# A change to a kernel

A Trainium2 kernel in raw Bass. Each change is traced through the code before it is run; then its result is given, and at the end why.

## The inputs

The reference program's inputs, by name, type and shape:

~~~text
x: float32 [8, 256, 256]
ctx_1024: float32 [8, 256, 256]
L0_xattn_Wq: float32 [256, 256]
L0_xattn_bq: float32 [256]
L0_xattn_Wk: float32 [256, 256]
L0_xattn_bk: float32 [256]
L0_xattn_Wv: float32 [256, 256]
L0_xattn_bv: float32 [256]
L0_xattn_Wo: float32 [256, 256]
L0_xattn_bo: float32 [256]
L0_ffn_router_w1: float32 [256, 128]
L0_ffn_router_w2: float32 [128, 16]
L0_ffn_w1: float32 [16, 256, 512]
L0_ffn_w2: float32 [16, 256, 512]
L0_ffn_w3: float32 [16, 512, 256]
L1_xattn_Wq: float32 [1024, 256]
L1_xattn_bq: float32 [1024]
L1_xattn_Wk: float32 [1024, 256]
L1_xattn_bk: float32 [1024]
L1_xattn_Wv: float32 [1024, 256]
L1_xattn_bv: float32 [1024]
L1_xattn_Wo: float32 [256, 1024]
L1_ffn_router_w: float32 [8, 256]
L1_ffn_w1: float32 [256, 3072]
L1_ffn_w2: float32 [3072, 256]
L2_ffn_ln_gamma: float32 [256]
L2_ffn_ln_beta: float32 [256]
L2_ffn_fc1_q: int32 [256, 1024]
L2_ffn_fc1_scales: float32 [2, 1024]
L2_ffn_fc1_bias: float32 [1024]
L2_ffn_fc2_q: int32 [1024, 256]
L2_ffn_fc2_scales: float32 [8, 256]
L2_ffn_fc2_bias: float32 [256]
L3_xattn_in_proj_weight: float32 [768, 256]
L3_xattn_in_proj_bias: float32 [768]
L3_xattn_out_proj_weight: float32 [256, 256]
L3_xattn_out_proj_bias: float32 [256]
L3_ffn_weight: float32 [256, 256]
L3_ffn_bias: float32 [256]
~~~

## The kernel

This version passes the check below. Parts that the changes do not touch are left out, as marked.

~~~python
from contextlib import ExitStack
import concourse.bass as bass
from concourse import mybir
P = 128
F32 = mybir.dt.float32
F32R = mybir.dt.float32r
I32 = mybir.dt.int32
U32 = mybir.dt.uint32
ALU = mybir.AluOpType
ACT = mybir.ActivationFunctionType
AX = mybir.AxisListType
B, S, D = 8, 256, 256
# ... lines 13 to 24 left out
def norm_stats(nc, dve, src, sem, buf, tile0, n, count, at=0):
# ... lines 26 to 35 left out
def norm_rstd(nc, pool, chip, sem, buf, n, count, at=0):
    pool.wait_ge(sem["veps"], count + 1)
    nc.gpsimd.tensor_tensor(buf.rstd[:, at:at + n], buf.veps[:, at:at + n], chip.minus_half[:, 0:n], ALU.pow).then_inc(sem["rstd"], 1)
def norm_apply(nc, dve, src, sem, buf, tile0, n, count, out, sem_out, at=0):
# ... lines 40 to 65 left out
def head_attention(nc, chip, stage, w, prefetch):
    H, HD = 16, 64
    SCALE = HD ** -0.5
    E = H * HD
    NCH = E // P
    HPC = P // HD
# ... lines 72 to 91 left out
    def rows(h):
        return (slice(0, HD), slice(HD, P)) if h % 2 == 0 else (slice(HD, P), slice(0, HD))
# ... lines 94 to 100 left out
    with ExitStack() as ctx:
# ... lines 102 to 126 left out
        sem = stage_semaphores(nc, chip, stage,
                   "stats aggr veps rstd hn zeros proj0 proj1 out ctx ctx_hi ctx_lo hT_hi hT_lo k_hi k_lo "
                   "q_hi q_lo vb score nmax prob rinv probn T probT pv oT oT_lo Wo_hi Wo_lo xadd wload x x_rest "
# ... lines 130 to 135 left out
        def placed(f, what, i):
            return sem[f"{what}_placed{i}"], 16 * COPIES[what] * (f + 1)
# ... lines 138 to 148 left out
        def _(sp):
# ... lines 150 to 159 left out
            def place(f, what, i):
                sp.wait_ge(sem[what + "_lo"], f * NCH + (i + 1) * CPR)
                hi, lo = fresh[what]
                for half in range(2):
                    own, other = rows(half)
                    heads = slice(2 * CPR * i + half, 2 * CPR * (i + 1), 2)
                    copies = [(k_hi, own, hi), (k_hi, other, hi), (k_lo, own, lo)] if what == "k" else [(q2, own, hi), (q2, other, lo)]
                    for to, at, part in copies:
                        sp.dma_start(to[at, heads, :].bitcast(F32), part[own, :, :].bitcast(F32)).then_inc(placed(f, what, i)[0], 16)
            def places(b, more, part=None):
                for s in range(NU):
                    for name, f in rounds_at(s, b, more, delay=1):
                        if name != "hT" and name[0] != "v":
                            place(f, *name)
                    if s == LAG + 2 and part is not None:
                        prefetch.part(sp, sem["wload"], part)
# ... lines 176 to 178 left out
            for what in "kq":
                place(0, what, 0)
# ... lines 181 to 190 left out
        def _(pe):
# ... lines 192 to 201 left out
            def front(f, name):
# ... lines 203 to 216 left out
                elif name[0] == "v":
                    half, j = divmod(name[1], TB)
                    passes = [(c, wt, kc) for c, wt in ((ctx_hi, W_hi), (ctx_hi, W_lo), (ctx_lo, W_hi)) for kc in range(KC)]
                    for n, (c, wt, kc) in enumerate(passes):
                        last = nc.tensor.matmul(ps[:, :], c[:, kc, j * P:(j + 1) * P], wt[:, kc, half * BANK:(half + 1) * BANK],
                                                start=(n == 0), stop=(n == len(passes) - 1))
                else:
                    hi, lo = (ctx_hi, ctx_lo) if name[0] == "k" else (hT_hi, hT_lo)
                    passes = [(wt, x, kc) for wt, x in ((W_hi, hi), (W_hi, lo), (W_lo, hi)) for kc in range(KC)]
                    for o in range(CPR):
                        c = name[1] * CPR + o
                        for n, (wt, x, kc) in enumerate(passes):
# ... lines 229 to 231 left out
            def scores(b, u):
                c, hh, qt = unit(u)
                if qt == 0 and c % CPR == 0:
                    pe.wait_ge(*placed(b, "k", c // CPR))
                    pe.wait_ge(*placed(b, "q", c // CPR))
# ... lines 237 to 248 left out
                last.then_inc(sem["T"], 1)
            def weighted_values(b, c):
# ... lines 251 to 254 left out
                for kc in range(KC):
                    for i in range(2):
                        at = (2 * c + i) * HD
                        last = nc.tensor.matmul(ps_o[c % 2][i * HD:(i + 1) * HD, :], vb[:, kc, at:at + HD], probT[:, c % 2, kc, i, :],
                                                start=(kc == 0), stop=(kc == KC - 1))
                last.then_inc(sem["pv"], 1)
            def output(b):
# ... lines 262 to 267 left out
                for qt in range(TB):
                    for c in range(NCH):
                        passes = (oT_hi[:, c, qt, :], w.Wo_hi), (oT_hi[:, c, qt, :], w.Wo_lo), (oT_lo(c)[:, qt, :], w.Wo_hi)
                        for n, (o, wt) in enumerate(passes):
# ... lines 272 to 389 left out
        def _(act):
# ... lines 391 to 398 left out
            def high_part(what, f, c):
                act.wait_ge(*projected(f, (what, c // CPR)))
                k, o = rounds.index((what, c // CPR)) % NPB, c % CPR
                if o == 0:
                    if c > 0:
                        act.wait_ge(*placed(f, what, c // CPR - 1))
                    elif not first(f):
                        act.wait_ge(*placed(f - 1, what, NKQ - 1))
# ... lines 407 to 412 left out
                    for c in range(name[1] * CPR, (name[1] + 1) * CPR):
                        high_part(name[0], f, c)
            def exponentials(b, u):
                act.wait_ge(sem["nmax"], b * NU + u + 1)
                for i in range(2):
                    last = nc.scalar.activation(prob[:, u % NPROB, i, :], ps_score[u % NB][:, i, :], ACT.Exp,
                                                bias=nmax[:, u % NPROB, i:i + 1], accum_out=rsum[:, u % NPROB, i:i + 1])
                last.then_inc(sem["prob"], 1)
            def keep_probT(b, u):
                c, hh, qt = unit(u)
                act.wait_ge(sem["T"], b * NU + u + 1)
                if qt == 0:
                    after(act, sem["pv"], b * NCH + c - 1)
                nc.scalar.copy(probT[:, c % 2, :, :, qt * P:(qt + 1) * P], ps_T[u % 2][:, :, :, :]).then_inc(sem["probT"], 1)
            def keep_output(b, c):
                act.wait_ge(sem["pv"], b * NCH + c + 1)
                nc.scalar.activation(oT_hi[:, c, :, :], ps_o[c % 2][:, :].rearrange("p (q s) -> p q s", q=TB), ACT.Identity,
                                     bias=w.bv[:, c:c + 1]).then_inc(sem["oT"], 1)
            def batch(b, more):
                for s in range(NU):
                    for name, f in rounds_at(s, b, more, delay=1):
                        read_round(f, name)
                    if s >= LAG:
                        keep_probT(b, s - LAG)
                    elif not first(b):
                        keep_probT(b - 1, NU + s - LAG)
                    exponentials(b, s)
                    if s > LAG and (s - LAG) % TB == 0:
                        keep_output(b, (s - LAG) // TB - 1)
                    elif s <= LAG and (NU + s - LAG) % TB == 0 and not first(b):
                        keep_output(b - 1, (NU + s - LAG) // TB - 1)
                    if more and s == CTX_STEP:
                        context_high(b + 1)
            for h in range(2):
                own, other = rows(h)
                finite = chip.ident[other, :].unsqueeze(1).unsqueeze(1).to_broadcast([HD, NCH, KC, P])
                last = nc.scalar.activation(k_lo[other, :, :].rearrange("p (c h) (a b) -> p c h a b", h=2, b=P)[:, :, h, :, :], finite, ACT.Copy, scale=0.0)
            last.then_inc(sem["zeros"], 1)
            context_high(0)
            for name in early:
                read_round(0, name)
            batch(0, True)
            with act.Fori(1, B - 1) as b:
                batch(b, True)
            batch(B - 1, False)
            for u in range(NU - LAG, NU + 1):
                if u < NU:
                    keep_probT(B - 1, u)
                if u % TB == 0:
                    keep_output(B - 1, u // TB - 1)
        @block.gpsimd
        def _(pool):
            chip.sems.clear_last_stage(nc)
            norm_rstd(nc, pool, chip, sem, nb, TB, 0)
            nc.gpsimd.tensor_copy(w.Wo_hi, w.WoT).then_inc(sem["Wo_hi"], 1)
            norm_rstd(nc, pool, chip, sem, nb, TB, 1)
            pool.wait_ge(sem["Wo_hi"], 1)
            nc.gpsimd.tensor_tensor(w.Wo_lo, w.WoT, w.Wo_hi.bitcast(F32), ALU.subtract).then_inc(sem["Wo_lo"], 1)
            with pool.Fori(2, B) as f:
                norm_rstd(nc, pool, chip, sem, nb, TB, f)
def narrow_head_attention(nc, chip, stage, w, prefetch, late=(), x_rest=(), linear=None, out=None, start=()):
    H, HD = 16, 16
    SCALE = HD ** -0.5
    E = H * HD
    NCH = E // P
    NPAIR = H // 2
    NT = B * NPAIR
    PPU = 4
    NUNIT = NT // PPU
    UPB = NPAIR // PPU
    PPG = 2
    NG = NT // PPG
    GPB = NPAIR // PPG
    RING = 4
    NPT = 4
    NO = 4
    NV = 3
    NPROJ = 3
    LAG = 7
    HALF = 64
# ... lines 493 to 498 stand in the diff
        EVENTS += [(8 * f - 10, 0, "hT", f), (8 * f - 8, 0, "q", f), (8 * f - 6 if f != 0 else -12, 0, "k", f),
                   (8 * f - 2, 1, "v", f), (8 * f + 20, 3, "out", f)]
    for u in range(NUNIT):
        EVENTS += [(4 * u + 4, 2, "mT", u), (4 * u + LAG + 6, 2, "OT", u), (4 * u + LAG + 8, 2, "BT", u)]
    BLOCK, TOP, TINY = 32, 7.5, 1e-30
    NBLK = TB * D // BLOCK
    ROUND = 1.5 * 2.0 ** 23
    EXPONENT = 0x7F800000
    ITEMS = range(B + 1) if linear else ()
    def item_step(i, k=0):
        return 8 * (i - 1) + 22 + k + (2 if i == B - 1 and k >= 3 else 0)
    for i in ITEMS:
        EVENTS.append((item_step(i) + 13, 4, "XT", i))
        if i > 0:
            EVENTS.append((item_step(i) + 17, 4, "lin", i - 1))
    EVENTS.sort()
    LAST = EVENTS[-1][0] + 1
    BANK_OF = {(kind, n): i % NPROJ for i, (s, o, kind, n) in enumerate(EVENTS)}
    BEFORE = {(kind, n): EVENTS[i - NPROJ][2:] if i >= NPROJ else None for i, (s, o, kind, n) in enumerate(EVENTS)}
    def rounds_at(s):
        return [(kind, n) for at, o, kind, n in EVENTS if at == s]
    def group_at(s):
        n, odd = divmod(s - LAG - PPG, PPG)
        return n if not odd and 0 <= n < NG else None
    with ExitStack() as ctx:
        def sb(name, shape, dt=F32):
            return ctx.enter_context(nc.sbuf_tensor(f"{stage}_{name}", shape, dt))
        def pb(name, shape):
            return ctx.enter_context(nc.psum_tensor(f"{stage}_{name}", shape, F32))
        nb = norm_buffers(nc, ctx, stage, TB)
        hn = sb("hn", [P, TB, D])
        hT_hi, hT_lo = sb("hT_hi", [P, KC, S], F32R), sb("hT_lo", [P, KC, S], F32R)
        ctxT = sb("ctxT", [P, KC, S])
        ctx_hi, ctx_lo = sb("ctx_hi", [P, KC, S], F32R), sb("ctx_lo", [P, KC, S], F32R)
        W_hi = [sb(f"W{kind}_hi", [P, KC, E], F32R) for kind in "qkv"]
        weights = {kind: (W, hi, lo) for kind, W, hi, lo in zip("qkv", (w.WqT, w.WkT, w.WvT), W_hi, (w.Wq_lo, w.Wk_lo, w.Wv_lo))}
        k_hi, k_lo, q_hi, q_lo = (sb(n, [P, NCH, S], F32R) for n in ("k_hi", "k_lo", "q_hi", "q_lo"))
        qa, ka = (sb(n, [P, RING, PPU, S], F32R) for n in ("qa", "ka"))
        vb = sb("vb", [P, NV, TB, H, STRIP])
        row_of_ones = sb("row_of_ones", [K2 - K1, S], F32R)
        probT = sb("probT", [P, NPT, 2, KC, S])
        osb = sb("osb", [P, NO, S])
        on = sb("on", [P, 2, TB, P])
        oT = sb("oT", [P, NCH, TB, P])
        nmax = sb("nmax", [P, 2, TB, 2 * PPU])
        m_hi, m_lo = (sb(n, [2 * PPU, 2, S], F32R) for n in ("m_hi", "m_lo"))
        rinv = sb("rinv", [P, 2, 2 * TB * PPU])
        if linear:
            lb = norm_buffers(nc, ctx, stage + "_l", TB)
            amax, qscale, iscale = (sb(n, [P, NBLK]) for n in ("amax", "qscale", "iscale"))
            l_hn, v, grid, low, t_, up, rows_, WT, xT = (linear.work[:, n, :, :] for n in range(9))
        ps_s = [pb(f"s{i}", [P, TB, S]) for i in range(2)]
        ps_t = [pb(f"t{i}", [P, KC, S]) for i in range(2)]
        ps_o = pb("o", [P, S])
        ps_proj = [pb(f"proj{i}", [P, BANK]) for i in range(NPROJ)]
        sem = stage_semaphores(nc, chip, stage,
                               "stats aggr veps rstd hn ones bq W_hi W_lo ctx ctx_hi ctx_lo xbias wload late x_next x_rest "
                               "row_of_ones ka_ones x_first ident k_raw q_raw v_raw consts hTp qp kp vp mTp OTp BTp outp hT_hi hT_lo q_hi q_lo k_hi k_lo vb m_hi m_lo rinv on oT xadd "
                               "score nmax st exp pv osb qrow0 qrow1 qrow2 qrow3 krow0 krow1 krow2 krow3 mrow0 mrow1"
                               + (" l_stats l_aggr l_veps l_rstd l_hn amax qscale iscale v grid unit low big t_ up upp step rows_ "
                                  "XTp linp kept l_xbias l_xadd stored" if linear else ""))
        l_sem = {name: sem["l_" + name] for name in "stats aggr veps rstd hn".split()} if linear else None
        projected = {"hT": "hTp", "q": "qp", "k": "kp", "v": "vp", "mT": "mTp", "OT": "OTp", "BT": "BTp", "out": "outp", "XT": "XTp", "lin": "linp"}
        consumed = {"hT": "hT_lo", "q": "q_lo", "k": "k_lo", "v": "vb", "mT": "m_lo", "OT": "on", "BT": "oT", "out": "xadd", "XT": "kept", "lin": "l_xadd"}
        ROWS = 2 * 3 * 16
        def placed(kind, u):
            return sem[f"{kind}row{u % RING}"], ROWS * (u // RING + 1)
        def three(a_hi, a_lo, b_hi, b_lo):
            return [(a, b, kc) for a, b in ((a_hi, b_hi), (a_hi, b_lo), (a_lo, b_hi)) for kc in range(KC)]
        def bank(kind, n):
            return ps_proj[BANK_OF[kind, n]]
        block = ctx.enter_context(nc.Block())
        @block.sync
        def _(sp):
            def context(f):
# ... lines 574 to 585 stand in the diff
            def place_unit(u):
                if u >= RING:
                    sp.wait_ge(sem["st"], 2 * PPU * (u - RING + 1))
                place("q", u)
                place("k", u)
            context(0)
            for name, dst, src in start:
                sp.dma_start(dst, src).then_inc(sem[name], 16)
            sp.wait_ge(sem["row_of_ones"], 1)
            for i in range(2):
                sp.dma_start(ka[i * HALF + K1:i * HALF + K2, :, :, :].rearrange("r g p s -> r (g p) s").bitcast(F32),
# ... lines 597 to 604 stand in the diff
                if u % UPB == 0 and u // UPB + 1 < B:
                    context(u // UPB + 1)
            if linear:
                for n in range(B):
                    sp.wait_ge(sem["l_xadd"], n + 1)
                    for j in range(n * TB, (n + 1) * TB):
                        sp.dma_start(out[j * P:(j + 1) * P, :], chip.x[:, j, :]).then_inc(sem["stored"], 16)
                sp.wait_ge(sem["stored"], 16 * TILES)
        @block.tensor
        def _(pe):
            def project(kind, n):
                if BEFORE[kind, n] is not None:
                    was, m = BEFORE[kind, n]
                    pe.wait_ge(sem[consumed[was]], m + 1)
                ps = bank(kind, n)
                if kind == "hT":
                    if n == 0 and start:
                        pe.wait_ge(sem["ident"], 16)
                    pe.wait_ge(sem["hn"], n + 1)
                    for j in range(TB):
                        for kc in range(KC):
                            last = nc.tensor.transpose(ps[:, kc * S + j * P:kc * S + (j + 1) * P], hn[:, j, kc * P:(kc + 1) * P], chip.ident[:, :])
                elif kind in "qkv":
                    if n == 0:
                        pe.wait_ge(sem["W_lo"], "kqv".index(kind) + 1)
                    _, hi, lo = weights[kind]
                    if kind == "q":
                        pe.wait_ge(sem["hT_lo"], n + 1)
                    else:
                        pe.wait_ge(sem["ctx_lo"], n + 1)
                    h_hi, h_lo = (hT_hi, hT_lo) if kind == "q" else (ctx_hi, ctx_lo)
                    for o in range(2):
                        if kind == "v":
                            passes = [(h[:, kc, o * P:(o + 1) * P], W[:, kc, :]) for h, W, kc in three(h_hi, h_lo, hi, lo)]
                        else:
                            passes = [(W[:, kc, o * P:(o + 1) * P], h[:, kc, :]) for W, h, kc in three(hi, lo, h_hi, h_lo)]
                        for i, (lhsT, rhs) in enumerate(passes):
                            last = nc.tensor.matmul(ps[:, o * S:(o + 1) * S], lhsT, rhs, start=(i == 0), stop=(i == len(passes) - 1))
                elif kind == "mT":
                    pe.wait_ge(sem["nmax"], 2 * PPU * (n + 1))
                    for qt in range(TB):
                        last = nc.tensor.transpose(ps[0:2 * PPU, qt * P:(qt + 1) * P], nmax[:, n % 2, qt, :], chip.ident[:, :])
                elif kind == "OT":
                    pe.wait_ge(sem["osb"], 2 * (n + 1))
                    for qt in range(TB):
                        for g in range(2):
                            at = (qt * 2 + g) * P
                            last = nc.tensor.transpose(ps[:, at:at + P], osb[:, (2 * n + g) % NO, qt * P:(qt + 1) * P], chip.ident[:, :])
                elif kind == "BT":
                    pe.wait_ge(sem["on"], n + 1)
                    for qt in range(TB):
                        last = nc.tensor.transpose(ps[:, qt * P:(qt + 1) * P], on[:, n % 2, qt, :], chip.ident[:, :])
                elif kind == "XT":
                    pe.wait_ge(sem["rows_"], n + 1)
                    for kc in range(KC):
                        for j in range(TB):
                            last = nc.tensor.transpose(ps[:, kc * S + j * P:kc * S + (j + 1) * P], rows_[:, j, kc * P:(kc + 1) * P], chip.ident[:, :])
                elif kind == "lin":
                    pe.wait_ge(sem["kept"], n + 2)
                    for j in range(TB):
                        for kc in range(KC):
                            last = nc.tensor.matmul(ps[:, j * D:(j + 1) * D], xT[:, kc, j * P:(j + 1) * P], WT[:, kc, :], start=(kc == 0), stop=(kc == KC - 1))
                else:
                    if n == 0 and late:
                        pe.wait_ge(sem["late"], 16 * len(late))
                    pe.wait_ge(sem["oT"], NCH * (n + 1))
                    for qt in range(TB):
                        for c in range(NCH):
                            last = nc.tensor.matmul(ps[:, qt * D:(qt + 1) * D], oT[:, c, qt, :], w.WoT[:, c, :], start=(c == 0), stop=(c == NCH - 1))
                last.then_inc(sem[projected[kind]], 1)
            def scores_and_shifted(T, t, i):
                o = 1 - i
                now, behind = 0 <= T < NT, 0 <= t < NT
                if now:
                    u, j = divmod(T, PPU)
                    if i == 0 and j == 0:
                        pe.wait_ge(*placed("q", u))
                        pe.wait_ge(*placed("k", u))
                    if T > 0:
                        pe.wait_ge(sem["nmax"], 2 * (T - 1) + i + 1)
# ... lines 685 to 692 left out
                for half in range(2):
                    if now:
                        rows = slice(i * HALF, i * HALF + K1)
                        last_s = nc.tensor.matmul(ps_s[i][:, half, :], qa[rows, u % RING, j, half * P:(half + 1) * P], ka[rows, u % RING, j, :],
                                                  start=True, stop=True)
                    if behind:
                        rows = slice(o * HALF, o * HALF + K2)
                        last_t = nc.tensor.matmul(ps_t[o][:, half, :], ka[rows, v % RING, m, half * P:(half + 1) * P], qa[rows, v % RING, m, :],
# ... lines 701 to 725 left out
        def _(dve):
# ... lines 727 to 738 left out
            def low_part(kind, f):
                lo, hi, bias = (k_lo, k_hi, w.bk) if kind == "k" else (q_lo, q_hi, w.bq)
# ... lines 741 to 744 left out
                for c in range(NCH):
                    if f > 0:
                        dve.wait_ge(*placed(kind, UPB * (f - 1) + c))
# ... lines 748 to 753 left out
            def normalise(u):
                dve.wait_ge(sem["OTp"], u + 1)
                heads = bank("OT", u)[:, :].rearrange("p (n s) -> p n s", s=STRIP)
                nc.vector.reciprocal(rinv[:, u % 2, :], heads[:, :, HD]).then_inc(sem["rinv"], 1)
                after(dve, sem["BTp"], u - 1)
                dve.wait_ge(sem["rinv"], u + 1)
                nc.vector.tensor_tensor(on[:, u % 2, :, :].rearrange("p q (h d) -> p (q h) d", d=HD), heads[:, :, 0:HD],
                                        rinv[:, u % 2, :].unsqueeze(2).to_broadcast([P, 2 * TB * PPU, HD]), ALU.mult).then_inc(sem["on"], 1)
# ... lines 762 to 769 left out
                    dve.wait_ge(sem["xbias"], b + 1)
                dve.wait_ge(sem["outp"], b + 1)
                xt = chip.x[:, b * TB:(b + 1) * TB, :]
                nc.vector.tensor_tensor(xt, xt, bank("out", b)[:, :].rearrange("p (j d) -> p j d", j=TB), ALU.add).then_inc(sem["xadd"], 1)
            def read_round(kind, n):
                if kind == "hT":
                    hT_low(n)
                elif kind in "qk":
                    low_part(kind, n)
                elif kind == "mT":
                    maxima_low(n)
                elif kind == "OT":
                    normalise(n)
                elif kind == "out":
                    add(n)
                elif kind == "lin":
                    linear_add(n)
            def linear_add(n):
                dve.wait_ge(sem["l_xbias"], n + 1)
                dve.wait_ge(sem["linp"], n + 1)
                xt = chip.x[:, n * TB:(n + 1) * TB, :]
                nc.vector.tensor_tensor(xt, xt, bank("lin", n)[:, :].rearrange("p (j d) -> p j d", j=TB), ALU.add).then_inc(sem["l_xadd"], 1)
            def quantise(i, k):
                src = (linear.W if i == 0 else l_hn[:, :, :]).rearrange("p j (n k) -> p j n k", k=BLOCK)
                blocks = lambda ap: ap.rearrange("p (j n) -> p j n", j=TB)
                if k == 0 and i > 0:
                    dve.wait_ge(sem["xadd"], i)
                    norm_stats(nc, dve, chip.x, l_sem, lb, (i - 1) * TB, TB, i - 1)
                elif k == 2 and i == B:
                    dve.wait_ge(sem["v"], i)
                    norm_apply(nc, dve, chip.x, l_sem, lb, (i - 1) * TB, TB, i - 1, l_hn, sem["l_hn"])
                elif k == 3:
                    if i == 0:
                        dve.wait_ge(sem["wload"], 32)
                    else:
                        dve.wait_ge(sem["l_hn"], i)
                    nc.vector.tensor_reduce(blocks(amax[:, :]), src, AX.X, ALU.max, apply_absolute_value=True).then_inc(sem["amax"], 1)
                    dve.wait_ge(sem["amax"], i + 1)
                    after(dve, sem["rows_"], i)
                    nc.vector.tensor_scalar(qscale[:, :], amax[:, :], 1.0 / TOP, TINY, ALU.mult, ALU.max).then_inc(sem["qscale"], 1)
                elif k == 4:
                    dve.wait_ge(sem["qscale"], i + 1)
                    nc.vector.reciprocal(iscale[:, :], qscale[:, :]).then_inc(sem["iscale"], 1)
                    dve.wait_ge(sem["iscale"], i + 1)
                    nc.vector.tensor_tensor(v[:, :, :].rearrange("p j (n k) -> p j n k", k=BLOCK), src,
                                            blocks(iscale[:, :]).unsqueeze(3).to_broadcast([P, TB, NBLK // TB, BLOCK]), ALU.mult).then_inc(sem["v"], 1)
                elif k == 5:
                    dve.wait_ge(sem["v"], i + 1)
                    after(dve, sem["upp"], i)
                    nc.vector.tensor_scalar(grid[:, :, :].bitcast(U32), v[:, :, :].bitcast(U32), EXPONENT, None, ALU.bitwise_and).then_inc(sem["grid"], 1)
                    dve.wait_ge(sem["grid"], i + 1)
                    nc.vector.tensor_scalar(grid[:, :, :], grid[:, :, :], 1.0, 1.0 / 8, ALU.max, ALU.mult).then_inc(sem["unit"], 1)
                elif k == 6:
                    dve.wait_ge(sem["unit"], i + 1)
                    nc.vector.scalar_tensor_tensor(low[:, :, :], grid[:, :, :], -0.5, v[:, :, :], ALU.mult, ALU.add).then_inc(sem["low"], 1)
                    dve.wait_ge(sem["low"], i + 1)
                    nc.vector.scalar_tensor_tensor(t_[:, :, :], grid[:, :, :], ROUND, low[:, :, :], ALU.mult, ALU.add).then_inc(sem["big"], 1)
                elif k == 7:
                    dve.wait_ge(sem["big"], i + 1)
                    nc.vector.scalar_tensor_tensor(t_[:, :, :], grid[:, :, :], -ROUND, t_[:, :, :], ALU.mult, ALU.add).then_inc(sem["t_"], 1)
                    dve.wait_ge(sem["t_"], i + 1)
                    nc.vector.tensor_tensor(up[:, :, :], t_[:, :, :], low[:, :, :], ALU.is_lt).then_inc(sem["up"], 1)
                elif k == 8 and i == B:
                    dve.wait_ge(sem["up"], i + 1)
                    nc.vector.tensor_tensor(up[:, :, :], up[:, :, :], grid[:, :, :], ALU.mult).then_inc(sem["upp"], 1)
                    dve.wait_ge(sem["upp"], i + 1)
                    nc.vector.tensor_tensor(t_[:, :, :], t_[:, :, :], up[:, :, :], ALU.add).then_inc(sem["step"], 1)
                    dve.wait_ge(sem["step"], i + 1)
                    dve.wait_ge(sem["XTp"], i)
                    nc.vector.tensor_tensor(rows_[:, :, :].rearrange("p j (n k) -> p j n k", k=BLOCK), t_[:, :, :].rearrange("p j (n k) -> p j n k", k=BLOCK),
                                            blocks(qscale[:, :]).unsqueeze(3).to_broadcast([P, TB, NBLK // TB, BLOCK]), ALU.mult).then_inc(sem["rows_"], 1)
            for T in range(FIRST, LAST + 1):
                if 0 <= T < NT:
                    largest(T, 0)
                for this in rounds_at(T - 1):
                    read_round(*this)
                if 0 <= T < NT:
                    largest(T, 1)
                for i in ITEMS:
                    for k in range(9):
# ... lines 850 to 856 stand in the diff
                            dve.wait_ge(sem["x_next"], 16)
# ... lines 858 to 864 stand in the diff
                    weights_low("k")
                if T == APPLY:
                    weights_low("q")
                    weights_low("v")
        @block.scalar
        def _(act):
            def weights_high(kind):
                W, hi, lo = weights[kind]
                if start:
                    act.wait_ge(sem[kind + "_raw"], 16 if kind == "v" else 32)
                if kind == "q":
                    nc.scalar.activation(hi[:, :, :], W, ACT.Copy, scale=SCALE).then_inc(sem["W_hi"], 1)
                else:
                    nc.scalar.copy(hi[:, :, :], W).then_inc(sem["W_hi"], 1)
            def context_high(f):
                act.wait_ge(sem["ctx"], 16 * KC * (f + 1))
                after(act, sem["vp"], f)
                nc.scalar.copy(ctx_hi[:, :, :], ctxT[:, :, :]).then_inc(sem["ctx_hi"], 1)
            def hT_high(f):
                act.wait_ge(sem["hTp"], f + 1)
                after(act, sem["qp"], f)
                nc.scalar.copy(hT_hi[:, :, :], bank("hT", f)[:, :].rearrange("p (k s) -> p k s", k=KC)).then_inc(sem["hT_hi"], 1)
            def high_part(kind, f):
                hi, bias = (k_hi, w.bk) if kind == "k" else (q_hi, w.bq)
                act.wait_ge(sem[kind + "p"], f + 1)
                if kind == "q" and f == 0:
                    act.wait_ge(sem["bq"], 1)
                ps = bank(kind, f)
                for c in range(NCH):
                    if f > 0:
                        act.wait_ge(*placed(kind, UPB * (f - 1) + c))
                    last = nc.scalar.activation(hi[:, c, :], ps[:, c * S:(c + 1) * S], ACT.Identity, bias=bias[:, c:c + 1])
                last.then_inc(sem[kind + "_hi"], 1)
            def keep_v(f):
                if f == 0:
                    act.wait_ge(sem["ones"], 1)
                act.wait_ge(sem["vp"], f + 1)
                after(act, sem["pv"], GPB * (f - NV + 1))
                nc.scalar.copy(vb[:, f % NV, :, :, 0:HD], bank("v", f)[:, :].rearrange("p (j h d) -> p j h d", j=TB, d=HD)).then_inc(sem["vb"], 1)
            def maxima_high(u):
                act.wait_ge(sem["mTp"], u + 1)
                if u >= 2:
                    act.wait_ge(sem[f"mrow{u % 2}"], 64 * (u // 2))
                nc.scalar.copy(m_hi[:, u % 2, :], bank("mT", u)[0:2 * PPU, 0:S]).then_inc(sem["m_hi"], 1)
            def place_maxima(u, t):
                part, name = (m_hi, "m_hi") if t == 0 else (m_lo, "m_lo")
                act.wait_ge(sem[name], u + 1)
                if t == 0 and u >= RING:
                    act.wait_ge(sem["st"], 2 * PPU * (u - RING + 1))
                for i in range(2):
                    row = i * HALF + K1 + t
                    act.dma_start(qa[row:row + 1, u % RING, :, :].bitcast(F32),
                                  part[i * PPU:(i + 1) * PPU, u % 2, :].bitcast(F32)).then_inc(sem[f"mrow{u % 2}"], 16)
            def keep_oT(u):
                b, c = divmod(u, UPB)
                if u == 0 and late:
                    act.wait_ge(sem["late"], 16 * len(late))
                act.wait_ge(sem["BTp"], u + 1)
                after(act, sem["outp"], b)
                nc.scalar.activation(oT[:, c, :, :], bank("BT", u)[:, 0:S].rearrange("p (q s) -> p q s", q=TB), ACT.Identity,
                                     bias=w.bv[:, c:c + 1]).then_inc(sem["oT"], 1)
            def keep_output(n):
                act.wait_ge(sem["pv"], n + 1)
                after(act, sem["OTp"], (n - NO) // 2 + 1)
                nc.scalar.copy(osb[:, n % NO, :], ps_o[:, :]).then_inc(sem["osb"], 1)
            def exponentials(t, i):
                act.wait_ge(sem["st"], 2 * t + (1 - i) + 1)
                after(act, sem["pv"], (t - NPT) // PPG + 1)
                nc.scalar.activation(probT[:, t % NPT, i, :, :], ps_t[i][:, :, :], ACT.Exp).then_inc(sem["exp"], 1)
            def read_round(kind, n):
                if kind == "hT":
                    hT_high(n)
                elif kind in "qk":
                    high_part(kind, n)
                elif kind == "v":
                    keep_v(n)
                elif kind == "mT":
                    maxima_high(n)
                elif kind == "BT":
                    keep_oT(n)
                elif kind == "XT":
                    keep_rows(n)
            def keep_rows(i):
                act.wait_ge(sem["XTp"], i + 1)
                after(act, sem["linp"], i - 1)
                nc.scalar.copy((WT if i == 0 else xT)[:, :, :], bank("XT", i)[:, :].rearrange("p (k s) -> p k s", k=KC)).then_inc(sem["kept"], 1)
            for T in range(FIRST, LAST + 1):
                t = T - LAG
                if T == STATS:
                    weights_high("k")
                if T == APPLY:
                    weights_high("q")
                    weights_high("v")
                    for dst, src in x_rest[:1]:
                        act.dma_start(dst, src).then_inc(sem["x_next"], 16)
                    for dst, src in late:
                        act.dma_start(dst, src).then_inc(sem["late"], 16)
                    for dst, src in x_rest[1:]:
# ... lines 963 to 968 stand in the diff
                if 0 <= t < NT:
                    exponentials(t, 1)
                for kind, n in rounds_at(T - 1):
                    if kind == "mT":
                        place_maxima(n, 0)
                if group_at(T - 1) is not None:
                    keep_output(group_at(T - 1))
                if 0 <= t < NT:
                    exponentials(t, 0)
                for kind, n in rounds_at(T - 1):
                    if kind == "mT":
                        place_maxima(n, 1)
                if T == (STATS if linear else NPAIR):
                    loads = prefetch(act, sem["wload"])
            act.wait_ge(sem["wload"], 16 * loads)
        @block.gpsimd
        def _(pool):
            chip.sems.clear_last_stage(nc)
            nc.gpsimd.memset(row_of_ones[:, :].bitcast(F32), 1.0).then_inc(sem["row_of_ones"], 1)
            if start:
                nc.gpsimd.memset(chip.minus_half[:, :], -0.5).then_inc(sem["consts"], 1)
                nc.gpsimd.memset(vb[:, :, :, :, :], 1.0).then_inc(sem["ones"], 1)
                pool.wait_ge(sem["consts"], 1)
            def output_bias(b):
                if w.bo is not None:
                    if b == 0 and late:
                        pool.wait_ge(sem["late"], 16 * len(late))
                    pool.wait_ge(sem["hn"], b + 1)
                    for j in range(TB):
                        last = nc.gpsimd.tensor_tensor(chip.x[:, b * TB + j, :], chip.x[:, b * TB + j, :], w.bo, ALU.add)
                    last.then_inc(sem["xbias"], 1)
            def context_low(f):
                pool.wait_ge(sem["ctx_hi"], f + 1)
                nc.gpsimd.tensor_tensor(ctx_lo[:, :, :], ctxT[:, :, :], ctx_hi[:, :, :].bitcast(F32), ALU.subtract).then_inc(sem["ctx_lo"], 1)
            def linear_norm(n):
                norm_rstd(nc, pool, chip, l_sem, lb, TB, n)
                if n == B - 1:
                    return
                pool.wait_ge(sem["l_rstd"], n + 1)
                after(pool, sem["v"], n + 1)
                for j in range(TB):
                    last = nc.gpsimd.tensor_scalar(l_hn[:, j, :], chip.x[:, n * TB + j, :], lb.mv[:, j, 0:1], lb.rstd[:, j:j + 1], ALU.subtract, ALU.mult)
                last.then_inc(sem["l_hn"], 1)
            def linear_bias(n):
                pool.wait_ge(sem["l_hn"], n + 1)
                xt = chip.x[:, n * TB:(n + 1) * TB, :]
                nc.gpsimd.tensor_tensor(xt, xt, linear.bias.unsqueeze(1).to_broadcast([P, TB, D]), ALU.add).then_inc(sem["l_xbias"], 1)
            def scale_rows(i):
                pool.wait_ge(sem["up"], i + 1)
                nc.gpsimd.tensor_tensor(up[:, :, :], up[:, :, :], grid[:, :, :], ALU.mult).then_inc(sem["upp"], 1)
                pool.wait_ge(sem["upp"], i + 1)
                nc.gpsimd.tensor_tensor(t_[:, :, :], t_[:, :, :], up[:, :, :], ALU.add).then_inc(sem["step"], 1)
                pool.wait_ge(sem["step"], i + 1)
                after(pool, sem["XTp"], i)
                for j in range(TB):
                    last = nc.gpsimd.tensor_tensor(rows_[:, j, :].rearrange("p (n k) -> p n k", k=BLOCK), t_[:, j, :].rearrange("p (n k) -> p n k", k=BLOCK),
                                                   qscale[:, j * NBLK // TB:(j + 1) * NBLK // TB].unsqueeze(2).to_broadcast([P, NBLK // TB, BLOCK]), ALU.mult)
                last.then_inc(sem["rows_"], 1)
            for T in range(FIRST, LAST + 1):
                for f in range(B):
                    if T == 8 * f + STATS:
                        norm_rstd(nc, pool, chip, sem, nb, TB, f)
                    if T == (8 * f + CTX if f != 0 else FIRST):
                        context_low(f)
                    if T == 8 * f + 4:
                        output_bias(f)
                if T == FIRST and not start:
                    nc.gpsimd.memset(vb[:, :, :, :, :], 1.0).then_inc(sem["ones"], 1)
                for i in ITEMS:
                    if i > 0 and T == item_step(i):
                        linear_norm(i - 1)
                    if i > 0 and T == item_step(i) + 4:
                        linear_bias(i - 1)
                    if i < B and T == item_step(i, 8):
                        scale_rows(i)
def expert_choice_ffn(nc, chip, stage, w, prefetch, heads):
    E, CAP, FF = 16, 64, 512
    RH = 128
    NF = FF // P
    SLOTS = B * CAP // P
# ... lines 1049 to 1052 left out
    with ExitStack() as ctx:
# ... lines 1054 to 1066 left out
        place = sb("place", [P, CAP], U32)
# ... lines 1068 to 1088 left out
        sem = stage_semaphores(nc, chip, stage,
                   "stats aggr veps rstd hn hTp hT hidden routerT logit top next nmax exp slotp slot "
                   "saved heads_hi heads_lo rows_due gathered0 gathered1 rowsTp rowsT up gate y y_hi y_lo rowsT_lo W_hi W_lo down weighted added wload raw")
# ... lines 1092 to 1117 left out
        def _(pe):
# ... lines 1119 to 1150 left out
            def up(e, q):
                pe.wait_ge(sem["W_lo"], 3 * (e + 1))
                pe.wait_ge(sem["rowsT_lo"], (e + 1) * KC)
                for f in range(NF):
                    after(pe, sem["y"], e * NF + f - 1)
                    for n, ps in enumerate((ps_gate, ps_value)):
                        for kc in range(KC):
                            for i, (W, h) in enumerate(three(matrix(W_hi[q], n), matrix(W_lo[q], n), rowsT_hi, rowsT_lo)):
# ... lines 1159 to 1161 left out
            def down(e, q):
                def product(s, fs):
                    for f in fs:
                        if s == 0 or f == NF - 1:
                            pe.wait_ge(sem["y_lo"], e * NF + f + 1)
                        for i, (h, W) in enumerate(three(y_hi, y_lo, matrix(W_hi[q], 2), matrix(W_lo[q], 2))):
# ... lines 1168 to 1202 left out
        def _(dve):
            def choose():
# ... lines 1205 to 1214 left out
                for i in range(CAP // TOP):
                    these = slice(i * TOP, (i + 1) * TOP)
                    then(nc.vector.max(best[:, these], prob[:, :]))
                    then(nc.vector.max_index(place[:, these], best[:, these], prob[:, :]))
# ... lines 1219 to 1223 left out
                for twice in range(2):
                    nc.vector.tensor_scalar(slots[:, 0, twice, :], best[:, :], rinv[:, :], None, ALU.mult)
                    last = nc.vector.tensor_copy(slots[:, 1, twice, :], place[:, :])
# ... lines 1227 to 1229 left out
                for i, out in enumerate((weight, token)):
# ... lines 1231 to 1267 left out
            def heads_low():
                for n, what in enumerate("kqv"):
# ... lines 1270 to 1408 left out
def context_attention(nc, chip, stage, prefetch, w, q):
    with ExitStack() as ctx:
# ... lines 1411 to 1428 left out
        sem = stage_semaphores(nc, chip, stage, "stats aggr veps rstd hn hTp hT score nmax prob T probT rinv out xadd ctxT ctxr wload raw taken")
        block = ctx.enter_context(nc.Block())
        @block.sync
        def _(sp):
# ... lines 1433 to 1438 left out
            for k, done in enumerate(chip.scattered):
# ... lines 1440 to 1474 left out
                last.then_inc(sem["T"], 1)
# ... lines 1476 to 1551 left out
        def _(act):
# ... lines 1553 to 1558 left out
                after(act, sem["T"], b)
# ... lines 1560 to 1565 left out
                act.wait_ge(sem["T"], b + 1)
                nc.scalar.copy(probT[:, :, :, :], ps_T[:, :, :, :]).then_inc(sem["probT"], 1)
            for k, done in enumerate(chip.scattered):
# ... lines 1569 to 1614 left out
    q.sem = semaphores(stage, "stats aggr veps rstd hn hTp hT hT_hi hT_lo dequant W_hi W_lo half_b2 up y y_hi y_lo down hb xres xadd wload")
    sa, sem = q.sa, q.sem
# ... lines 1617 to 1656 left out
def quantised_ffn(nc, chip, stage, w, prefetch, q):
    F = 1024
    NF = F // P
    with ExitStack() as ctx:
# ... lines 1661 to 1664 left out
        na, h, hT_hi, hT_lo, sa, sem = q.na, q.h, q.hT_hi, q.hT_lo, q.sa, q.sem
# ... lines 1666 to 1682 left out
        def _(pe):
            def up(g):
                pe.wait_ge(sem["hT_lo"], (g + 1) * KC)
                for f in range(NF):
                    after(pe, sem["y"], g * NF + f - 1)
                    for kc in range(KC):
                        for i, (Wp, h) in enumerate(three(W_hi[0], W_lo[0], hT_hi, hT_lo)):
# ... lines 1690 to 1692 left out
            def down(g):
                for t in range(GT):
                    if t % 2 == 0:
                        after(pe, sem["xadd"], g * 2 + t // 2 - 1)
                    for f in range(NF):
                        if t == 0:
                            pe.wait_ge(sem["y_lo"], g * NF + f + 1)
                        for i, (h, Wp) in enumerate(three(y_hi, y_lo, W_hi[1], W_lo[1])):
# ... lines 1701 to 1773 left out
def top2_experts(nc, chip, stage, w, prefetch):
# ... lines 1775 to 1778 left out
    NCH = sum(WIDTHS) // P
# ... lines 1780 to 1786 left out
    with ExitStack() as ctx:
# ... lines 1788 to 1842 left out
        sem = stage_semaphores(nc, chip, stage,
                   "consts late cleared stats aggr veps rstd hn saved hTp hT routed score top both rank W_hi W_lo_pool W_lo_dve col pair rows table "
                   "gathered0 gathered1 gathered2 gathered3 gathered4 gathered5 hT_last scoreT scorep rowsTp rowsT rowsT_lo up relu sq yTp y_hi y_lo down z")
# ... lines 1846 to 1863 left out
        def _(sp):
            sp.dma_start(route[:, :], chip.route_dram).then_inc(sem["consts"], 16)
            for part in prefetch.late_parts:
                prefetch.part(sp, sem["late"], part)
# ... lines 1868 to 1875 left out
        def _(pe):
# ... lines 1877 to 1913 left out
            def up(t, at):
                pe.wait_ge(sem["rowsT_lo"], t + 1)
                after(pe, sem["relu"], t - 1)
                for kc in range(KC):
                    for i, (h, W) in enumerate(three(rowsT_hi, rowsT_lo, W1_hi, W1_lo)):
# ... lines 1919 to 1927 left out
            def down(t, at):
                pe.wait_ge(sem["y_lo"], t + 1)
                after(pe, sem["z"], t - 1)
                for f in range(NFT):
                    for i, (h, W) in enumerate(three(y_hi, y_lo, W2_hi, W2_lo)):
# ... lines 1933 to 1959 left out
        def _(dve):
# ... lines 1961 to 1992 left out
            def choose(place):
                countdown = w.countdown.unsqueeze(1).to_broadcast([P, TILES, E])
                source = (score, rest)[place]
                then(nc.vector.tensor_reduce(best[:, place, :], source[:, :, :], AX.X, ALU.max))
                then(nc.vector.tensor_tensor(key[:, :, :], source[:, :, :], spread(best[:, place, :]), ALU.is_equal))
                then(nc.vector.tensor_tensor(key[:, :, :], key[:, :, :], countdown, ALU.mult))
                then(nc.vector.tensor_reduce(keymax[:, place, :], key[:, :, :], AX.X, ALU.max))
                then(nc.vector.tensor_tensor(onehot[:, place, :, :], spread(keymax[:, place, :]), countdown, ALU.is_equal))
# ... lines 2001 to 2233 left out
    def fetch(sp, sem, late=True):
# ... lines 2235 to 2277 left out
def load_top2(a, at, parts, high):
# ... lines 2279 to 2295 left out
    prefetch.part = lambda sp, sem, i: fetch(sp, sem, [(w.W2[:, i * each:(i + 1) * each, :], W2[:, i * each:(i + 1) * each, :])])
# ... lines 2297 to 2381 left out
def arrays_of(i):
# ... lines 2383 to 2418 left out
    over = lambda row: np.broadcast_to(np.asarray(row, np.float32), (P, len(row)))
# ... lines 2420 to 2436 left out
~~~

## The check

Each version is built for the chip and then run in the instruction-level simulator with its race detector on. The run must end, and the outputs must be finite and agree with the reference within bounds. A version can fail by a data race, a semaphore race, a deadlock, NaN or inf, wrong values, a read of memory that it has not written, or a refusal by the build. The simulator fills memory that was never written with NaN and refuses most reads of bytes that still belong to an earlier tile.

## Change 1, to the kernel above

~~~diff
--- before.py
+++ after.py
@@ -493,6 +493,7 @@
     K1, K2 = 3 * HD, 3 * HD + 2
     STRIP = 2 * HD
     STATS, APPLY, CTX = -14, -13, -9
+    SECOND = -8
     FIRST = STATS
     EVENTS = []
     for f in range(B):
@@ -574,12 +575,12 @@
                 after(sp, sem["ctx_lo"], f)
                 for kc in range(KC):
                     sp.dma_start(ctxT[:, kc, :], chip.ctxT_dram[kc * P:(kc + 1) * P, f * S:(f + 1) * S]).then_inc(sem["ctx"], 16)
-            def place(kind, u):
+            def place(kind, u, halves=(0, 1)):
                 f, c = divmod(u, UPB)
                 hi, lo, to = (q_hi, q_lo, qa) if kind == "q" else (k_hi, k_lo, ka)
                 sp.wait_ge(sem[kind + "_lo"], f + 1)
                 for t, part in enumerate((hi, lo, hi) if kind == "q" else (hi, hi, lo)):
-                    for i in range(2):
+                    for i in halves:
                         row = i * HALF + t * HD
                         sp.dma_start(to[row:row + HD, u % RING, :, :].bitcast(F32),
                                      part[i * HALF:(i + 1) * HALF, c, :].bitcast(F32)).then_inc(placed(kind, u)[0], 16)
@@ -597,8 +598,8 @@
                              row_of_ones[:, :].bitcast(F32).unsqueeze(1).to_broadcast([K2 - K1, RING * PPU, S])).then_inc(sem["ka_ones"], 16)
             context(1)
             place("k", 0)
+            place("q", 0, halves=(0,))
             place("k", 1)
-            place("q", 0)
             place("q", 1)
             for u in range(2, NUNIT):
                 place_unit(u)
@@ -850,7 +851,7 @@
                         if T == item_step(i, k):
                             quantise(i, k)
                 for f in range(B):
-                    if T == 8 * f + STATS:
+                    if T == (8 * f + STATS if f != 1 else SECOND):
                         if f == 0 and start:
                             dve.wait_ge(sem["x_first"], 16)
                         if f == 1 and x_rest:
@@ -858,7 +859,7 @@
                         if f == 2 and x_rest:
                             dve.wait_ge(sem["x_rest"], 16)
                         norm_stats(nc, dve, chip.x, sem, nb, f * TB, TB, f)
-                    if T == 8 * f + APPLY:
+                    if T == (8 * f + APPLY if f != 1 else SECOND):
                         after(dve, sem["hTp"], f)
                         norm_apply(nc, dve, chip.x, sem, nb, f * TB, TB, f, hn, sem["hn"])
                 if T == STATS:
@@ -963,6 +964,11 @@
                         act.dma_start(dst, src).then_inc(sem["x_rest"], 16)
                 for this in rounds_at(T - 1):
                     read_round(*this)
+                if T == SECOND + 1:
+                    act.wait_ge(sem["q_lo"], 1)
+                    for t, part in enumerate((q_hi, q_lo, q_hi)):
+                        row = HALF + t * HD
+                        act.dma_start(qa[row:row + HD, 0, :, :].bitcast(F32), part[HALF:2 * HALF, 0, :].bitcast(F32)).then_inc(placed("q", 0)[0], 16)
                 for f in range(B):
                     if T == (8 * f + CTX if f != 0 else FIRST):
                         context_high(f)
~~~

### Trace

**Step 1, the hunks in order.**
- Hunk 1 adds the constant `SECOND = -8`.
- Hunk 2 gives the sync engine's `place` a `halves` argument. It touches `qa`, `ka`, `q_hi`, `q_lo` and the `qrow*`/`krow*` semaphores.
- Hunk 3 places only half 0 of q unit 0 from the sync engine, and does so before `place("k", 1)`.
- Hunks 4 and 5 move `norm_stats` of batch 1 from T = -6 and `norm_apply` of batch 1 from T = -5 to T = -8 on VectorE. They touch `nb`, `hn`, `hn`'s semaphore, `x_next` and `hTp`.
- Hunk 6 adds, inside ScalarE's `for T` loop at T = -7, a wait on `q_lo` and three DMAs into rows 64.. of `qa[:, 0]`, incrementing `qrow0`. It uses the names `t`, `part` and `row`.

**Step 2, constants.** HD = 16, HALF = 64, PPU = 4, RING = 4, NPAIR = 8, NT = 64, UPB = 2, LAG = 7, FIRST = -14. Early events are k0 at -12, hT0 at -10, q0 at -8, hT1 and v0 at -2, q1 at 0, k1 at 2, and mT0 at 4.

**Step 3, hunks 2 and 3: does `qrow0` still reach its total?** `placed("q", 0)` returns `qrow0` and 2*3*16 = 96. The sync engine gives 3 DMAs of 16 = 48, and ScalarE gives 3 of 16 = 48. The sum is 96. The next increments of `qrow0` are for unit 4, after `sp.wait_ge(sem["st"], 8)`, which follows TensorE's own wait for 96. No partial set can meet the threshold.

**Step 4, the sync order.** The sequence is now k0, wait `q_lo` 1, half of q0, k1, q1. `q_lo` 1 needs projection q0 and its two readers at T = -7. None of them waits on `krow1`. This order is harmless.

**Step 5, hunks 4 and 5: can VectorE wait for ever at T = -8?** `dve.wait_ge(sem["x_next"], 16)` is fed by ScalarE's DMA at T = -13. `after(dve, sem["hTp"], 1)` needs hT0, which TensorE projects from `hn` 1, issued by VectorE at T = -13. The rstd of batch 1 is made by GpSimd at T = -6. Before that GpSimd does only `norm_rstd` 0 and `context_low(0)`, plus memsets. `context_low(0)` waits for `ctx_hi` 1 from ScalarE at T = -14. `norm_rstd` 1 waits for `veps` 2, which `norm_stats` makes at T = -8. No cycle is seen there.

**Step 6, does the early batch 1 norm overwrite something live?** `hn` of batch 0 is read by the hT0 transposes, and the `hTp` wait covers them. `nb` of batch 0 is read by `norm_apply(0)`. VectorE handles hT0 at T = -9, and hT0 depends on `hn` 1, so that apply is finished. Whether `norm_apply` waits on `rstd` internally is in lines left out. At f = 0 nothing printed between T = -14 and T = -13 makes that wait, so it has to be inside the helper. `output_bias(1)` waits for `hn` 2 before it changes x. These accesses are ordered.

**Step 7, hunk 6: are the DMAs themselves right?** For t = 0, 1, 2 the rows are 64, 80 and 96, each 16 rows of [4, 256]. The source is 64 partitions of 256. Both sides hold 16384 elements. This is what `place` would send for i = 1. The maxima rows start at 64 + 48 = 112, so they do not overlap. ScalarE may issue DMAs. `act.wait_ge(sem["q_lo"], 1)` comes after `high_part("q", 0)` of the same T (`rounds_at(-8)`), so VectorE has its input and the wait is met.

**Step 8, which names does the new block bind?** The loop starts with `t = T - LAG`. The new code runs `for t, part in enumerate((q_hi, q_lo, q_hi)):` in the same function body, not in a helper. At T = -7 the value of `t` was -14. After the enumerate it is 2. Does anything below read `t` in the same trip? The next lines are the `context_high` loop, with no match at -7 (8f - 9 for f ≥ 1 starts at -1), and then:

`if 0 <= t < NT: exponentials(t, 1)`

With t = 2 and NT = 64 the test is true, where -14 made it false. So `exponentials(2, 1)` is issued at T = -7, and `exponentials(2, 0)` later in the same trip.

**Step 9, what does that call wait for?** It begins `act.wait_ge(sem["st"], 2 * t + (1 - i) + 1)`, here 4 + 0 + 1 = 5. `st` counts the shifted products on TensorE. `behind` in `scores_and_shifted` needs t ≥ 0, and ScalarE and VectorE place that at step T = 7 or later by LAG. The increment line itself is left out, but its meaning is fixed by `exponentials`, and it can come only with those products.

**Step 10, can TensorE get there while ScalarE sits at T = -7?** The event k1 stands at step 2, ahead of 7. `project("k", 1)` does `pe.wait_ge(sem["ctx_lo"], 2)`. GpSimd's `context_low(1)` does `pool.wait_ge(sem["ctx_hi"], 2)`. `ctx_hi` 2 comes from ScalarE's `context_high(1)` at T = 8 - 9 = -1, after the trip that is stuck. The cycle is ScalarE on `st`, TensorE on `ctx_lo`, GpSimd on `ctx_hi`, and back to ScalarE.

A second link agrees. The mT0 maxima reach `qa` only through ScalarE's `maxima_high` and `place_maxima` after T = 4, and the bank rotation also needs ScalarE's `keep_v`. The Trainium skill's page "Debugging Trainium Hangs" names an unsatisfiable set of semaphore waits as a usual source of kernel hangs, and this is one.

**Step 11, could an earlier fault come first?** The exponential never starts, so its read of `ps_t[1]`, not yet written, does not occur. The name `t` is an ordinary Python local, so the build does not object. From T = -6 on `t` is reassigned, but those instructions stand behind the blocked one in ScalarE's stream. The DMAs of step 7 complete correctly before the stall.

**Step 12, weighing.** The split of q0 and the earlier norm of batch 1 both hold in what is printed. The reused loop variable puts `exponentials(2, 1)` about sixteen steps early, behind a wait for `st` 5 that needs ScalarE's own later work. It is certain on every schedule and depends on no timing. The forecast is a hang in the narrow attention stage, with ScalarE waiting on `st`.

Verdict before the run: it deadlocks (chance of passing: 2 in 100).

### Result

The version deadlocked.

~~~text
DeadlockException: Deadlock detected!
simulate(): machine quiescent with 48 timeline(s) still parked — deadlock:
  core 0 I-2164: parked on SemWait { wait: SyncWait { sync_type: semaphore, id: 153, ant_name: Some("a0_hT_hi"), wait_mode: sem_ge_imm, wait_value: Some(2), wait_reg: None }, receive_overhead_ns: 7 }
  core 0 I-2753: parked on SemWait { wait: SyncWait { sync_type: semaphore, id: 168, ant_name: Some("a0_st"), wait_mode: sem_ge_imm, wait_value: Some(5), wait_reg: None }, receive_overhead_ns: 8 }
  core 0 I-3577: parked on SemWait { wait: SyncWait { sync_type: semaphore, id: 130, ant_name: Some("a0_ctx_hi"), wait_mode: sem_ge_imm, wait_value: Some(2), wait_reg: None }, receive_overhead_ns: 35 }
[cut]
~~~

## Trying a fix

Steps 8 to 10 found this fault: the message's wait for `a0_st` at 5 is `exponentials(2, 1)`, and those for `a0_ctx_hi` at 2 and `a0_hT_hi` at 2 need ScalarE's later trips. The list is cut. The repair must leave the trip's `t` alone, so the new loop's variable is renamed.

~~~diff
--- before.py
+++ after.py
@@ -967,6 +967,6 @@
                 if T == SECOND + 1:
                     act.wait_ge(sem["q_lo"], 1)
-                    for t, part in enumerate((q_hi, q_lo, q_hi)):
-                        row = HALF + t * HD
+                    for third, part in enumerate((q_hi, q_lo, q_hi)):
+                        row = HALF + third * HD
                         act.dma_start(qa[row:row + HD, 0, :, :].bitcast(F32), part[HALF:2 * HALF, 0, :].bitcast(F32)).then_inc(placed("q", 0)[0], 16)
                 for f in range(B):
~~~

With `t` still -14 at T = -7, both tests `0 <= t < NT` are false and ScalarE goes on to `context_high(1)` at T = -1. The three DMAs keep rows 64, 80 and 96, and `qrow0` still reaches 48 + 48 = 96. What remains is a fault that the stall hid: the early batch 1 norm rests on left-out lines of the helpers, and `qrow0` now has increments from two queues. Both read as ordered, so a pass is likely. Chance of passing: 85 in 100.

The patched version passed the check.

The pass confirms the cure: `t` stays -14 at T = -7, no order is added, and the q0 split and the earlier batch 1 norm both stay. The forecast's "What remains is a fault that the stall hid" is false as worded, since no such fault showed. Neither of those two parts was tested alone, and the patched version was not run on a chip. No printed line shows the same slip elsewhere.

## Why change 1 failed

The deciding rule comes from the code: a Python loop variable outlives its loop, and each engine executes its waits in program order. Before the change, the sync engine's `for t, part in enumerate(...)` stood inside the helper `place`, whose names are its own. In ScalarE's step loop `t` was bound only by `t = T - LAG`.

A chip would hang too, since the wait is unsatisfiable on any timing. Not run on a chip.

The trace in hindsight. Steps 8 and 9 decided it. Step 8 holds, and so does the wait for `st` at 5 in step 9. Step 9 is false where it says that VectorE places the shifted products by `LAG`: the printed VectorE step loop never uses `LAG`, and those products are TensorE's.

Step 10 is false in "The cycle is ScalarE on `st`, TensorE on `ctx_lo`". TensorE meets q1 at event step 0 before k1 at step 2, and q1 needs `hT_lo` 2, hence `hT_hi` 2, which ScalarE gives only at T = -1. GpSimd's wait on `ctx_hi` 2 is real but is a side branch.

Step 9 placed the `st` increment from left-out lines, and step 6 rested on an unprinted wait in `norm_apply`. The patched version keeps the q0 split and the early batch 1 norm and passes, which settles the doubt of step 6 for the simulator only. The doubt of step 9 is met by the message, in which that wait on `st` is never satisfied.

To carry over. When a block is inlined into an engine's long step loop, list every name it binds and look for reads of the same name before it is bound again, in that trip or a later one, such as a guard `if 0 <= t < NT`. Then follow the instruction that the changed guard admits to its wait.
